# A change to a kernel

A Trainium2 kernel in raw Bass. Each change is traced through the code before it is run; then its result is given, and at the end why.

## The inputs

From the reference program:

~~~python
kernel_name = 'mk_sandwich_d2_jaxref_r8_0720e9'
~~~

The reference program's inputs, by name, type and shape:

~~~text
L0_attn_h: float32 [2, 512, 256]
L0_attn_wq: float32 [2048, 256]
L0_attn_bq: float32 [2048]
L0_attn_wk: float32 [2048, 256]
L0_attn_bk: float32 [2048]
L0_attn_wv: float32 [2048, 256]
L0_attn_bv: float32 [2048]
L0_attn_wo: float32 [256, 2048]
L0_attn_bo: float32 [256]
L0_attn_ln_g: float32 [256]
L0_attn_ln_b: float32 [256]
L0_ffn_gate_W_packed: int32 [2048, 128]
L0_ffn_gate_scales: float32 [2048, 8]
L0_ffn_up_W_packed: int32 [2048, 128]
L0_ffn_up_scales: float32 [2048, 8]
L0_ffn_down_W_packed: int32 [256, 1024]
L0_ffn_down_scales: float32 [256, 64]
L1_attn_W_qkv: float32 [768, 256]
L1_attn_W_out: float32 [256, 256]
L1_ffn_lut: float32 [16]
L1_ffn_gate_idx: int32 [688, 256]
L1_ffn_up_idx: int32 [688, 256]
L1_ffn_down_idx: int32 [256, 688]
~~~

## The kernel

This version passes the check below. Parts that the changes do not touch are left out, as marked.

~~~python
from contextlib import ExitStack
import concourse.bass as bass
from concourse import mybir
ALU = mybir.AluOpType
ACT = mybir.ActivationFunctionType
AX_X = mybir.AxisListType.X
F32 = mybir.dt.float32
F16 = mybir.dt.float16
BF16 = mybir.dt.bfloat16
FP8 = mybir.dt.float8e4
I32 = mybir.dt.int32
U16 = mybir.dt.uint16
U8 = mybir.dt.uint8
P = 128
B, S, D = 2, 512, 256
TPB = S // P
KC = D // P
HEADS, DK = 16, 128
HD = HEADS * DK
LN_EPS = 1e-5
MASKED = -1e30
X_SCALE = 16.0
W_SCALE = 256.0
P_SCALE = 64.0
UNITS = B * HEADS
TRI = TPB * (TPB + 1) // 2
W_COLS = 1024
W_PIECES = HEADS + 2
LOWS_AT = {-2: (1,), **{s: (s + 3,) for s in range(-1, HEADS - 1)}}
POOL_COLS = 3 * D
RESIDUAL_STEPS = {10: 0, 12: 1}
X0_NORM_AT = {2: (1, "nrm"), 7: (0, "xa"), 9: (1, "xa")}
BYTES_AT = tuple(range(UNITS - 6, UNITS - 2))
X0_TURN_AT = {4: 0, 5: 1}
MLP = 2048
M_TILES = MLP // P
NIBBLES = 2
Q_BLOCK = 32
Q_ROWS = Q_BLOCK // NIBBLES
Q_COLS = 512
Q_PIECES = 3 * MLP // Q_COLS
FP4_AS_FP8 = 64.0
DW = 1024
FT = D // P
ATT_SCALE = 16.0
CUM_EPS = 1e-9
OUT1_SCALE = (D // 16) ** -0.5
FFN_SCALE = 1 / W_SCALE
ATT1_SCALE = OUT1_SCALE / (ATT_SCALE * W_SCALE)
INTER = 688
I_TILES = -(-INTER // P)
LUT = 16
GU_COLS = KC * 2 * INTER
DOWN_COLS = I_TILES * D
HALF = P // 2
CHUNKS = tuple((c, min(512, GU_COLS - c)) for c in range(0, GU_COLS, 512)) + tuple(
    (GU_COLS + c, 512) for c in range(0, DOWN_COLS, 512))
LOOKUPS = 2 * len(CHUNKS)
LOOKUP_SLOTS = ((range(0, 4), 0), (range(9, 11), 8), (range(13, 16), 12))
SUMS = ((0, 0), (0, 1), (2, 0), (1, 1), (2, 1), (3, 0), (3, 1))
BY_ACT = ((0, 0), (0, 1), (1, 0), (2, 0))
COPIED = ((0, 0), (0, 1), (2, 0), (3, 0))
NORMS = ((0, 0), (0, 1), (1, 0), (2, 0), (1, 1), (2, 1), (3, 0), (3, 1))
TURNS = ((0, 0), (0, 1), (1, 0), (1, 1), (2, 0), (3, 0), (2, 1), (3, 1))
def sandwich(nc, x_in, per_head, bqT, bkT, bvT, bo, gT, bT, ropes, w1T, packed, scales, codes, lut, out):
    with ExitStack() as ctx:
        def sb(name, shape, dt):
            return ctx.enter_context(nc.sbuf_tensor(name, shape, dt))
        def sem(name):
            return ctx.enter_context(nc.semaphore(name))
        bank = [ctx.enter_context(nc.psum_tensor(f"bank{i}", [P, 512], F32)) for i in range(8)]
        acc_bank, row_bank, proj_bank, o_bank = bank[0:2], bank[2:6], bank[6], bank[7]
        S_bank, T_bank = row_bank[0:2], row_bank[2:4]
        x = sb("x", [P, B * TPB, D], F32)
        xa = sb("xa", [P, B * TPB, D], F32)
        nrm = sb("nrm", [P, B * TPB, D], F32)
        y = sb("y", [P, TPB, D], F32)
        stats = sb("stats", [P, TPB, 6], F32)
        mv = sb("mv", [P, TPB, 2], F32)
        mv0 = sb("mv0", [P, B, TPB, 2], F32)
        std0 = sb("std0", [P, 4, TPB], F32)
        rstd0 = sb("rstd0", [P, 4, TPB], F32)
        shift0 = sb("shift0", [P, 4, TPB], F32)
        eps_twice = sb("eps_twice", [P, 1], F32)
        std = sb("std", [P, TPB], F32)
        rstd = sb("rstd", [P, TPB], F32)
        shift = sb("shift", [P, TPB], F32)
        eps_ln = sb("eps_ln", [P, 1], F32)
        eps_ffn = sb("eps_ffn", [P, 1], F32)
        eps_out1 = sb("eps_out1", [P, 1], F32)
        unread = sb("unread", [P, 1], F32)
        xT = sb("xT", [P, 2, S], F32)
        stage = sb("stage", [P, 4, W_COLS], F32)
        xTh = sb("xTh", [P, KC, B * S], F16)
        xTl = sb("xTl", [P, KC, B * S], F16)
        identf = sb("identf", [P, P], F32)
        identb = sb("identb", [P, P], BF16)
        maskb = sb("maskb", [P, P], BF16)
        zerob = sb("zerob", [P, 512], BF16)
        w_all_h = sb("w_all_h", [P, HEADS, W_COLS], F16)
        w_all_l = sb("w_all_l", [P, HEADS, W_COLS], F16)
        wh, wl = ([a[:, 4 * i:4 * i + 4, :].rearrange("p h n -> p (h n)") for i in range(4)] for a in (w_all_h, w_all_l))
        bias_q = sb("bias_q", [P, HEADS], F32)
        bias_k = sb("bias_k", [P, HEADS], F32)
        bias_v = sb("bias_v", [P, HEADS], F32)
        bo_row = sb("bo_row", [P, D], F32)
        ln_g = sb("ln_g", [P, KC], F32)
        ln_b = sb("ln_b", [P, KC], F32)
        rope = sb("rope", [P, 2, S], F32)
        w1h = sb("w1h", [P, KC, DW], F16)
        w1l = sb("w1l", [P, KC, DW], F16)
        raw = stage[:, 0:2, :].rearrange("p i n -> p (i n)").bitcast(I32).rearrange("p (i n) -> p i n", n=Q_COLS)
        scl = stage[:, 2:4, :].rearrange("p i n -> p (i n)").rearrange("p (i n) -> p i n", n=Q_COLS)
        byte = xT[:, 0, :].bitcast(U8).rearrange("p (i n) -> p i n", n=Q_COLS)
        lut_row = sb("lut_row", [P, LUT], F32)
        w2dh = sb("w2dh", [P, DOWN_COLS], F16)
        w2dl = sb("w2dl", [P, DOWN_COLS], F16)
        lut_own = sb("lut_own", [P, LUT // 2], F32)
        lut_h = sb("lut_h", [P, LUT // 2], F16)
        lut_rest = sb("lut_rest", [P, LUT // 2], F32)
        entry = sb("entry", [P, LUT // 2], F32)
        twice = sb("twice", [P, HALF], F32)
        spread = sb("spread", [P, LUT // 2, P], F16)
        turned = sb("turned", [P, 2, 4, S], F32)
        rr = sb("rr", [P, 2, S], F32)
        qkh = sb("qkh", [P, 2, 2, S], F16)
        qkl = sb("qkl", [P, 2, 2, S], F16)
        vh = sb("vh", [P, 2, S], F16)
        vl = sb("vl", [P, 2, S], F16)
        rscaled = sb("rscaled", [P, 2, TPB], F32)
        nmax = sb("nmax", [P, 2, TPB], F32)
        psum_row = sb("psum_row", [P, 2, TPB], F32)
        rinv = sb("rinv", [P, 2, TPB], F32)
        parts = sb("parts", [P, 2 * TRI * P], F16)
        pT = sb("pT", [P, 2, TPB, 2, S], F16)
        oh = sb("oh", [P, 2, S], F16)
        ol = sb("ol", [P, 2, S], F16)
        gel = turned[:, 0, 0:2, :]
        inter = turned[:, 0, 2:4, :]
        spare = turned[:, 1, :, :]
        prob = pT[:, :, :, :, :].rearrange("p w k i n -> p (w k i n)").bitcast(F32).rearrange(
            "p (w k n) -> p w k n", w=2, n=S)
        row_parts = [parts[:, q * (q + 1) * P:(q + 1) * (q + 2) * P].rearrange("p (k i n) -> p k i n", i=2, n=P)
                     for q in range(TPB)]
        ih = [qkh[:, i, 0, :] for i in range(2)]
        il = [qkl[:, i, 0, :] for i in range(2)]
        G_bank, U_bank = S_bank, T_bank
        side_bank = bank[6:8]
        w32 = [rr, rope]
        bits = [prob[:, 0, i, :].bitcast(U8).rearrange("p (e n) -> p e n", n=Q_COLS) for i in range(NIBBLES)]
        idx = xa[:, :, :].rearrange("p t n -> p (t n)").bitcast(I32).rearrange("p (i n) -> p i n", n=512)
        idx16 = xT[:, 1, :].bitcast(F16).rearrange("p (i n) -> p i n", n=512)
        rope16 = spare[:, :, :].rearrange("p f s -> p (f s)").bitcast(F16).rearrange("p (e n) -> p e n", n=512)
        r16 = [a[:, :, :].rearrange("p w s -> p (w s)").bitcast(F16).rearrange("p (e n) -> p e n", n=512) for a in (rr, rope)]
        hot = [[rope16[:, e, :] for e in range(LUT // 2)], [r16[e // 4][:, e % 4, :] for e in range(LUT // 2)]]
        neg, expo, pos, phi = ([a] * (B * FT - 1) + [z] for a, z in (
            (prob[:, 0, 0:2, :], spare[:, 0:2, :]), (prob[:, 0, 2:4, :], spare[:, 2:4, :]),
            (prob[:, 1, 0:2, :], rr), (prob[:, 1, 2:4, :], rope)))
        kv, kv_sum, k_sum, num, den, att, ones = [stage[:, i // 2, i % 2 * 512:(i % 2 + 1) * 512] for i in range(7)]
        atth = [parts[:, i * S:(i + 1) * S] for i in range(FT)]
        attl = [parts[:, (FT + i) * S:(FT + i + 1) * S] for i in range(FT)]
        fh = [w.rearrange("p (c n) -> p c n", c=NIBBLES) for w in wh[0:3]]
        fl = [w.rearrange("p (c n) -> p c n", c=NIBBLES) for w in wl[0:3]]
        s_x = [sem("s_x0"), sem("s_x1")]
        s_small = sem("s_small")
        s_rope = sem("s_rope")
        s_bo = sem("s_bo")
        s_pT = [sem(f"s_pT{q}") for q in range(TPB)]
        g_wl = sem("g_wl")
        s_w = [sem(f"s_w{i}") for i in range(4)]
        s_out = sem("s_out")
        s_raw = [sem(f"s_raw{i}") for i in range(4)]
        s_idx = [sem(f"s_idx{i}") for i in range(4)]
        s_lut = sem("s_lut")
        d_bits = sem("d_bits")
        a_byte = sem("a_byte")
        a_fh = sem("a_fh")
        d_fl = sem("d_fl")
        g_w32 = sem("g_w32")
        d_lut = sem("d_lut")
        a_lut = sem("a_lut")
        a_idx16 = sem("a_idx16")
        d_hot = sem("d_hot")
        t_lut = sem("t_lut")
        a_w2 = sem("a_w2")
        g_twice = sem("g_twice")
        d_entry = sem("d_entry")
        t_gate = sem("t_gate")
        t_up = sem("t_up")
        t_down = sem("t_down")
        a_gelu = sem("a_gelu")
        d_inter = sem("d_inter")
        a_ih = sem("a_ih")
        g_il = sem("g_il")
        t_qkv = sem("t_qkv")
        d_neg = sem("d_neg")
        a_pos = sem("a_pos")
        a_expo = sem("a_expo")
        g_phi = sem("g_phi")
        d_kv = sem("d_kv")
        d_cum = sem("d_cum")
        g_num = sem("g_num")
        d_den = sem("d_den")
        d_att = sem("d_att")
        a_atth = sem("a_atth")
        g_attl = sem("g_attl")
        t_out1 = sem("t_out1")
        g_const = sem("g_const")
        g_ident = sem("g_ident")
        d_bn = sem("d_bn")
        d_var = sem("d_var")
        a_std = sem("a_std")
        d_rstd = sem("d_rstd")
        d_shift = sem("d_shift")
        a_y = sem("a_y")
        a_nrm = sem("a_nrm")
        d_bn0 = sem("d_bn0")
        d_var0 = sem("d_var0")
        a_std0 = sem("a_std0")
        d_rstd0 = sem("d_rstd0")
        d_nrm0 = sem("d_nrm0")
        a_nrm0 = sem("a_nrm0")
        a_xa = sem("a_xa")
        d_nrm = sem("d_nrm")
        d_vec = sem("d_vec")
        g_res = sem("g_res")
        t_xT = sem("t_xT")
        d_xT = sem("d_xT")
        a_xTh = sem("a_xTh")
        d_xTl = sem("d_xTl")
        a_wh = sem("a_wh")
        d_wl = sem("d_wl")
        t_proj = sem("t_proj")
        t_v = sem("t_v")
        t_S = sem("t_S")
        t_pv = sem("t_pv")
        t_op = sem("t_op")
        a_exp = sem("a_exp")
        a_ph = sem("a_ph")
        a_qkh = sem("a_qkh")
        a_vh = sem("a_vh")
        a_oh = sem("a_oh")
        d_max = sem("d_max")
        d_rope = sem("d_rope")
        d_pl = sem("d_pl")
        d_vl = sem("d_vl")
        a_rinv = sem("a_rinv")
        d_rinv = sem("d_rinv")
        d_ol = sem("d_ol")
        d_acc = sem("d_acc")
        d_y = sem("d_y")
        d_x = sem("d_x")
        d_x0 = sem("d_x0")
        g_rot = sem("g_rot")
        g_qkl = sem("g_qkl")
        x_tok = x_in.rearrange("b (t p) d -> p (b t) d", p=P)
        out_tok = out.rearrange("b (t p) d -> p (b t) d", p=P)
        w1_dram = w1T.rearrange("(c p) n -> p c n", p=P)
        def w_high(j):
            return w_all_h[:, j, :] if j < HEADS else w1h[:, j - HEADS, :]
        def w_low(j):
            return w_all_l[:, j, :] if j < HEADS else w1l[:, j - HEADS, :]
        def of_head(h, w, c=0):
            o = w * D + c * DK
            n = D if w == 3 else DK
            return [a[:, h, o:o + n] for a in (w_all_h, w_all_l)]
        def lows_before(j):
            return min(j, HEADS), max(j - 1, 0)
        def q_piece(j):
            c0 = j // 3 * Q_COLS
            return j % 3, slice(c0, c0 + Q_COLS)
        def lookup(s):
            c0, n = CHUNKS[s // 2]
            rows = slice(s % 2 * HALF, (s % 2 + 1) * HALF)
            if c0 < GU_COLS:
                return c0, n, rows, wh[3][rows, c0:c0 + n], wl[3][rows, c0:c0 + n]
            return c0, n, rows, w2dh[rows, c0 - GU_COLS:c0 - GU_COLS + n], w2dl[rows, c0 - GU_COLS:c0 - GU_COLS + n]
        def lookups_beside(m):
            for slots, first_lookup in LOOKUP_SLOTS:
                if m in slots:
                    s = first_lookup + 2 * (m - slots[0])
                    return s, s + 1
            return ()
        def unpack_beside(m):
            j = 3 * (m // 4 + 1) + m % 4
            return j if m % 4 < 3 and j < Q_PIECES else None
        def y_event(phase, b):
            k = NORMS.index((phase, b))
            return 2 * k - (b if phase == 3 else 0)
        def turn_bank(phase, b, c):
            return (proj_bank, S_bank[0])[c] if (phase, b) == (1, 0) else side_bank[c]
        def qkv_bank(n, w):
            return side_bank[(3 * (n % FT) + w) % 2]
        def i_rows(m):
            return min(P, INTER - m * P)
        block = ctx.enter_context(nc.Block())
        STEPS = range(-2, UNITS + 2)
        def there(u):
            return 0 <= u < UNITS
        def head(u):
            return u // HEADS, u % HEADS, u % 2
        @block.sync
        def _(sp):
            def load_x(b):
                sp.dma_start(x[:, b * TPB:(b + 1) * TPB, :], x_tok[:, b * TPB:(b + 1) * TPB, :]).then_inc(s_x[b], 16)
            def load_w(j):
                if j >= 4:
                    by_dve, by_pool = lows_before(j - 3)
                    if by_pool:
                        sp.wait_ge(g_wl, by_pool)
                    sp.wait_ge(d_wl, by_dve)
                src = per_head[j] if j < HEADS else w1_dram[:, j - HEADS, :]
                sp.dma_start(stage[:, j % 4, :], src).then_inc(s_w[j % 4], 16)
            def load_fp4(j):
                w, cols = q_piece(j)
                if j >= 4:
                    sp.wait_ge(g_w32, NIBBLES * (j - 3))
                sp.dma_start(raw[:, j % 4, :], packed[w, :, cols]).then_inc(s_raw[j % 4], 16)
                sp.dma_start(scl[:, j % 4, :], scales[w, :, cols]).then_inc(s_raw[j % 4], 16)
# ... lines 320 to 349 left out
                load_fp4(j)
            sp.wait_ge(d_acc, B)
            for s in range(LOOKUPS):
                if s >= 4:
                    sp.wait_ge(a_idx16, s - 3)
                c0, n, rows, _, _ = lookup(s)
                for h in range(2):
                    sp.dma_start(idx[h * HALF:(h + 1) * HALF, s % 4, 0:n], codes[rows, c0:c0 + n]).then_inc(s_idx[s % 4], 16)
            for b in range(B):
                sp.wait_ge(d_x, NORMS.index((3, b)))
                sp.dma_start(out_tok[:, b * TPB:(b + 1) * TPB, :], x[:, b * TPB:(b + 1) * TPB, :]).then_inc(s_out, 16)
            sp.wait_ge(s_out, 16 * B)
        @block.gpsimd
        def _(pool):
            pool.memset(identf[:, :], 0.0).then_inc(g_const, 1)
            pool.memset(identb[:, :], 0.0).then_inc(g_const, 1)
            pool.memset(maskb[:, :], 0.0).then_inc(g_const, 1)
            pool.memset(eps_ln[:, :], LN_EPS).then_inc(g_const, 1)
            pool.memset(eps_ffn[:, :], LN_EPS / FFN_SCALE ** 2).then_inc(g_const, 1)
            pool.memset(eps_out1[:, :], LN_EPS / ATT1_SCALE ** 2).then_inc(g_const, 1)
            pool.memset(zerob[:, :], 0.0).then_inc(g_const, 1)
            pool.memset(eps_twice[:, :], LN_EPS ** 2).then_inc(g_const, 1)
            pool.wait_ge(g_const, 8)
            for m in (identf, identb):
                pool.affine_select(out=m[:, :], in_=m[:, :], compare_op=ALU.not_equal, fill=1.0, base=0,
                                   pattern=[[-1, P]], channel_multiplier=1).then_inc(g_ident, 1)
            pool.affine_select(out=maskb[:, :], in_=maskb[:, :], compare_op=ALU.is_ge, fill=MASKED, base=0,
                               pattern=[[-1, P]], channel_multiplier=1).then_inc(g_ident, 1)
            pool.wait_ge(g_ident, 3)
            pool.tensor_tensor(twice[:, :], identf[:, 0:HALF], identf[:, HALF:P], ALU.add).then_inc(g_twice, 1)
            def low_w(j):
                pool.wait_ge(a_wh, j + 1)
                n = POOL_COLS if j < HEADS else W_COLS
                pool.tensor_tensor(w_low(j)[:, 0:n], stage[:, j % 4, 0:n], w_high(j)[:, 0:n], ALU.subtract).then_inc(g_wl, 1)
            def residual(b):
                pool.wait_ge(s_bo, 16)
                pool.wait_ge(a_xa, b + 1)
                for t in range(b * TPB, (b + 1) * TPB):
                    last = pool.tensor_tensor(xa[:, t, :], xa[:, t, :], bo_row[:, :], ALU.add)
                last.then_inc(g_res, 1)
            def rotate(u):
                b, h, p = head(u)
                low, high = slice(0, HALF), slice(HALF, P)
                cos_a, sin_a, cos_b, sin_b = (turned[:, p, i, :] for i in range(4))
                pool.wait_ge(d_rope, 2 * u + 2)
                if u:
                    pool.wait_ge(g_qkl, 2 * u)
                pieces = [j for k in range(-2, u - 1) for j in LOWS_AT.get(k, ())]
                pool.wait_ge(g_wl, len(pieces))
                if u - 2 in RESIDUAL_STEPS:
                    pool.wait_ge(g_res, RESIDUAL_STEPS[u - 2] + 1)
                for w, part in enumerate((low, high)):
                    pool.tensor_tensor(rr[low, w, :], cos_a[part], sin_b[part], ALU.subtract)
                    pool.tensor_tensor(rr[high, w, :], cos_b[part], sin_a[part], ALU.add).then_inc(g_rot, 1)
            def low_qk(u):
                b, h, p = head(u)
                pool.wait_ge(g_rot, 2 * u + 2)
                for w in range(2):
                    pool.wait_ge(a_qkh, 2 * u + w + 1)
                    pool.tensor_tensor(qkl[:, p, w, :], rr[:, w, :], qkh[:, p, w, :], ALU.subtract).then_inc(g_qkl, 1)
            def step(s):
                if there(s + 1):
                    rotate(s + 1)
                    low_qk(s + 1)
                for j in LOWS_AT.get(s, ()):
                    low_w(j)
                if s in RESIDUAL_STEPS:
                    residual(RESIDUAL_STEPS[s])
            def scaled(j):
                pool.wait_ge(d_bits, 2 * j + 2)
                if j >= 2:
                    pool.wait_ge(d_fl, NIBBLES * (j - 1))
                for c in range(NIBBLES):
                    code = bits[j % 2][:, c, :].bitcast(FP8)
                    pool.tensor_tensor(w32[j % 2][:, c, :], code, scl[:, j % 4, :], ALU.mult).then_inc(g_w32, 1)
            def low_inter(n, rows=P):
                pool.wait_ge(a_ih, n + 1)
                pool.tensor_tensor(il[n % 2][0:rows, :], inter[0:rows, n % 2, :], ih[n % 2][0:rows, :],
                                   ALU.subtract).then_inc(g_il, 1)
            def features(n):
                for w in range(2):
                    pool.wait_ge(a_expo, 2 * n + w + 1)
                    pool.tensor_tensor(phi[n][:, w, :], pos[n][:, w, :], expo[n][:, w, :], ALU.add).then_inc(g_phi, 1)
            def numerator(n):
                pool.wait_ge(d_cum, n + 1)
                pool.tensor_tensor(num, phi[n][:, 0, :], kv_sum, ALU.mult).then_inc(g_num, 1)
            def low_att(n):
                pool.wait_ge(a_atth, n + 1)
                pool.tensor_tensor(attl[n % FT], att, atth[n % FT], ALU.subtract).then_inc(g_attl, 1)
            for s in STEPS:
                step(s)
            pool.wait_ge(g_qkl, 2 * UNITS)
            for j in range(3):
                scaled(j)
            for m in range(M_TILES):
                low_inter(m)
                if unpack_beside(m):
                    scaled(unpack_beside(m))
            for m in range(M_TILES):
                low_inter(M_TILES + m)
                if m == 5:
                    features(0)
                if m == 6:
                    numerator(0)
                if m == 7:
                    low_att(0)
                    features(1)
                if m == 8:
                    numerator(1)
                if m == 9:
                    low_att(1)
            for m in range(I_TILES):
                if m == 2:
                    features(FT)
                if m == 4:
                    low_att(FT)
                if m == 5:
                    numerator(FT + 1)
                    low_att(FT + 1)
                low_inter(B * M_TILES + m, i_rows(m))
                if m == 3:
                    numerator(FT)
                    features(FT + 1)
            for m in range(I_TILES):
                low_inter(B * M_TILES + I_TILES + m, i_rows(m))
        @block.scalar
        def _(act):
            def std_of(event, eps=eps_ln):
                act.wait_ge(d_var, event + 1)
                act.activation(std[:, :], mv[:, :, 1], ACT.Sqrt, bias=eps[:, 0:1]).then_inc(a_std, 1)
            def std_y(phase, b):
                std_of(y_event(phase, b), eps_ln if (phase, b) in COPIED else eps_out1 if phase == 2 else eps_ffn)
            def std_x(phase, b):
                std_of(y_event(phase, b) + 1)
            for dst, src in ((ln_g, gT), (ln_b, bT), (bias_q, bqT), (bias_k, bkT), (bias_v, bvT)):
                act.dma_start(dst[:, :], src).then_inc(s_small, 16)
            act.dma_start(rope[:, :, :], ropes.rearrange("f p s -> p f s")).then_inc(s_rope, 16)
            act.wait_ge(g_const, 8)
            def std0_of(i, b, eps, scale=1.0):
                act.wait_ge(d_var0, b + 1)
                act.activation(std0[:, i, :], mv0[:, b, :, 1], ACT.Sqrt, bias=eps[:, 0:1], scale=scale).then_inc(a_std0, 1)
            def normal_x0(b, what):
                i = 1 if what == "nrm" else 2 + b
                dst, done = (nrm, a_nrm0) if what == "nrm" else (xa, a_xa)
                act.wait_ge(d_rstd0, 3)
                for t in range(TPB):
                    last = act.activation(dst[:, b * TPB + t, :], x[:, b * TPB + t, :], ACT.Identity,
                                          scale=rstd0[:, i, t:t + 1], bias=shift0[:, i, t:t + 1])
                last.then_inc(done, 1)
            def normal(dst, src):
                for t in range(TPB):
                    last = act.activation(dst[t], src[t], ACT.Identity, scale=rstd[:, t:t + 1], bias=shift[:, t:t + 1])
                return last
            def normal_y(phase, b):
                act.wait_ge(d_shift, 2 * BY_ACT.index((phase, b)) + 1)
                src = [y[:, t, :] if (phase, b) in COPIED else acc_bank[t // 2][:, t % 2 * D:t % 2 * D + D] for t in range(TPB)]
                normal([y[:, t, :] for t in range(TPB)], src).then_inc(a_y, 1)
            def normal_x(phase, b):
                act.wait_ge(d_shift, 2 * BY_ACT.index((phase, b)) + 2)
                normal([nrm[:, b * TPB + t, :] for t in range(TPB)], [x[:, b * TPB + t, :] for t in range(TPB)]).then_inc(a_nrm, 1)
            def high_xT0(b, cs=range(KC)):
                for c in cs:
                    act.wait_ge(d_xT, b * KC + c + 1)
                    act.activation(xTh[:, c, b * S:(b + 1) * S], xT[:, c, :], ACT.Copy).then_inc(a_xTh, 1)
            def high_w(j):
                act.wait_ge(s_w[j % 4], 16 * (j // 4 + 1))
                n = POOL_COLS if 0 < j < HEADS else W_COLS
                for cols in (slice(0, n), slice(n, W_COLS))[:1 if n == W_COLS else 2]:
                    last = act.activation(w_high(j)[:, cols], stage[:, j % 4, cols], ACT.Copy, scale=W_SCALE)
                if j:
                    last = act.activation(stage[:, j % 4, 0:n], stage[:, j % 4, 0:n], ACT.Copy, scale=W_SCALE)
                last.then_inc(a_wh, 1)
            def table(func):
                act.activation(unread[:, :], eps_ln[:, :], func)
# ... lines 524 to 532 left out
            def exp(u, q):
                b, h, p = head(u)
                row = row_bank[q][:, 0:(q + 1) * P]
                act.wait_ge(d_max, TPB * u + q + 1)
                act.activation(row, row, ACT.Exp, bias=nmax[:, p, q:q + 1],
                               accum_out=psum_row[:, p, q:q + 1]).then_inc(a_exp, 1)
# ... lines 539 to 548 left out
            def high_qk(u, w):
                b, h, p = head(u)
                act.wait_ge(g_rot, 2 * u + w + 1)
                if u >= 2:
                    act.wait_ge(t_S, TPB * (u - 1))
                act.activation(qkh[:, p, w, :], rr[:, w, :], ACT.Copy).then_inc(a_qkh, 1)
            def high_v(u):
                b, h, p = head(u)
                act.wait_ge(t_v, u + 1)
                act.activation(vh[:, p, :], o_bank[:, :], ACT.Copy, scale=1 / (X_SCALE * W_SCALE)).then_inc(a_vh, 1)
            def high_o(u):
                b, h, p = head(u)
                act.wait_ge(t_pv, u + 1)
                if u >= 2:
                    act.wait_ge(t_op, u - 1)
                act.activation(oh[:, p, :], o_bank[:, :], ACT.Identity, bias=bias_v[:, h:h + 1]).then_inc(a_oh, 1)
# ... lines 565 to 592 left out
            def to_bytes(j):
                act.wait_ge(s_raw[j % 4], 32 * (j // 4 + 1))
                if j >= 4:
                    act.wait_ge(d_bits, 2 * (j - 3))
                act.activation(byte[:, j % 4, :], raw[:, j % 4, :], ACT.Copy).then_inc(a_byte, 1)
            def spread_entry(e):
                act.wait_ge(d_lut, 3)
                act.wait_ge(g_twice, 1)
                act.activation(spread[:, e, 0:HALF], twice[:, :], ACT.Copy, scale=lut_own[:, e:e + 1])
                act.activation(spread[:, e, HALF:P], twice[:, :], ACT.Copy, scale=lut_rest[:, e:e + 1]).then_inc(a_lut, 1)
            def high_fp4(j):
                w, cols = q_piece(j)
                for c in range(NIBBLES):
                    act.wait_ge(g_w32, NIBBLES * j + c + 1)
                    act.activation(fh[w][:, c, cols], w32[j % 2][:, c, :], ACT.Copy, scale=W_SCALE * FP4_AS_FP8).then_inc(a_fh, 1)
            def high_xT(phase, b):
                for c in range(KC):
                    act.wait_ge(t_xT, TURNS.index((phase, b)) * KC + c + 1)
                    act.activation(xTh[:, c, b * S:(b + 1) * S], turn_bank(phase, b, c)[:, :], ACT.Copy, scale=X_SCALE).then_inc(a_xTh, 1)
            def to_idx16(s):
                n = CHUNKS[s // 2][1]
                act.wait_ge(s_idx[s % 4], 32 * (s // 4 + 1))
                if s >= 2:
                    act.wait_ge(d_hot, s - 1)
                act.activation(idx16[:, s % 2, 0:n], idx[:, s % 4, 0:n], ACT.Copy).then_inc(a_idx16, 1)
            def looked_up(s):
                c0, n, rows, w_h, w_l = lookup(s)
                act.wait_ge(t_lut, s + 1)
                act.activation(w_h, side_bank[1 - s % 2][0:HALF, 0:n], ACT.Copy)
                act.activation(w_l, side_bank[1 - s % 2][HALF:P, 0:n], ACT.Copy).then_inc(a_w2, 1)
# ... lines 623 to 642 left out
            def high_att(n):
                act.wait_ge(d_att, n + 1)
                if n >= FT:
                    act.wait_ge(t_out1, n // FT)
                act.activation(atth[n % FT], att, ACT.Copy).then_inc(a_atth, 1)
            act.wait_ge(d_vec, 5)
            for s in STEPS:
# ... lines 650 to 698 left out
            def beside_fourth(m):
                if m == 1:
                    std_y(3, 0)
# ... lines 702 to 740 left out
        def _(dve):
# ... lines 742 to 745 left out
            def spread_of(event, src):
                for t in range(TPB):
                    last = dve.bn_stats(stats[:, t, :], src[t])
                last.then_inc(d_bn, 1)
                dve.wait_ge(d_bn, event + 1)
                for t in range(TPB):
                    last = dve.bn_aggr(mv[:, t, :], stats[:, t, :])
                last.then_inc(d_var, 1)
            def rstd_of(event):
                dve.wait_ge(a_std, event + 1)
                dve.reciprocal(rstd[:, :], std[:, :]).then_inc(d_rstd, 1)
                dve.wait_ge(d_rstd, event + 1)
            def normalised(dst, src):
                for t in range(TPB):
                    last = dve.tensor_scalar(dst[t], src[t], mv[:, t, 0:1], rstd[:, t:t + 1], ALU.subtract, ALU.mult)
                return last
            def tile_spread(t0, src):
                for t in (t0, t0 + 1):
                    last = dve.bn_stats(stats[:, t, :], src[:, t, :])
                if t == TPB - 1:
                    last.then_inc(d_bn, 1)
            def gathered(event):
                dve.wait_ge(d_bn, event + 1)
                for t in range(TPB):
                    last = dve.bn_aggr(mv[:, t, :], stats[:, t, :])
                last.then_inc(d_var, 1)
            def shifted(event):
                rstd_of(event)
                dve.scalar_tensor_tensor(out=shift[:, :], in0=mv[:, :, 0], scalar=-1.0, in1=rstd[:, :],
                                         op0=ALU.mult, op1=ALU.mult).then_inc(d_shift, 1)
            def row_tiles(a, b):
                return [a[:, b * TPB + t, :] for t in range(TPB)]
            def spread0(b):
                dve.wait_ge(s_x[b], 16)
                for t in range(TPB):
                    last = dve.bn_stats(stats[:, t, :], x[:, b * TPB + t, :])
                last.then_inc(d_bn0, 1)
                dve.wait_ge(d_bn0, b + 1)
                for t in range(TPB):
                    last = dve.bn_aggr(mv0[:, b, t, :], stats[:, t, :])
                last.then_inc(d_var0, 1)
            def first_norm():
                dve.wait_ge(a_std0, 1)
                dve.reciprocal(rstd0[:, 0, :], std0[:, 0, :]).then_inc(d_rstd0, 1)
                dve.wait_ge(d_rstd0, 1)
                for t in range(TPB):
                    last = dve.tensor_scalar(nrm[:, t, :], x[:, t, :], mv0[:, 0, t, 0:1], rstd0[:, 0, t:t + 1],
                                             ALU.subtract, ALU.mult)
                last.then_inc(d_nrm0, 1)
            def other_norms():
                dve.wait_ge(a_std0, 4)
                dve.reciprocal(rstd0[:, 1:4, :], std0[:, 1:4, :]).then_inc(d_rstd0, 1)
                dve.wait_ge(d_rstd0, 2)
                for i, b in ((1, 1), (2, 0), (3, 1)):
                    last = dve.scalar_tensor_tensor(out=shift0[:, i, :], in0=mv0[:, b, :, 0], scalar=-1.0, in1=rstd0[:, i, :],
                                                    op0=ALU.mult, op1=ALU.mult)
                last.then_inc(d_rstd0, 1)
            def turned_x0(b, cs=range(KC)):
                for c in cs:
                    n = b * KC + c
                    dve.wait_ge(t_xT, n + 1)
                    dve.tensor_scalar(xT[:, c, :], (proj_bank if b else T_bank[c])[:, :], ln_g[:, c:c + 1], ln_b[:, c:c + 1],
                                      ALU.mult, ALU.add).then_inc(d_xT, 1)
            def low_xT0(b, cs=range(KC)):
                for c in cs:
                    dve.wait_ge(a_xTh, b * KC + c + 1)
                    dve.tensor_tensor(xTl[:, c, b * S:(b + 1) * S], xT[:, c, :], xTh[:, c, b * S:(b + 1) * S],
                                      ALU.subtract).then_inc(d_xTl, 1)
            def low_w(j):
                cols = slice(POOL_COLS if j else 0, W_COLS)
                dve.wait_ge(a_wh, j + 1)
                dve.scalar_tensor_tensor(out=w_low(j)[:, cols], in0=stage[:, j % 4, cols], scalar=W_SCALE,
                                         in1=w_high(j)[:, cols], op0=ALU.mult, op1=ALU.subtract).then_inc(d_wl, 1)
            def prepare(s):
                for j in LOWS_AT.get(s, ()):
                    if j < HEADS:
                        low_w(j)
# ... lines 823 to 826 left out
            for v, scale in ((ln_g, X_SCALE), (ln_b, X_SCALE), (bias_v, P_SCALE), (bias_q, X_SCALE * W_SCALE),
                             (bias_k, X_SCALE * W_SCALE)):
                dve.tensor_scalar(v[:, :], v[:, :], scale, None, ALU.mult).then_inc(d_vec, 1)
            dve.wait_ge(d_vec, 5)
            turned_x0(0)
# ... lines 832 to 843 left out
            def signed(j):
                r = byte[:, j % 4, :].bitcast(U16)
                low, high, sign = (bits[j % 2][:, i, :].bitcast(U16) for i in range(3))
                dve.wait_ge(d_bits, 2 * j + 1)
                dve.tensor_tensor(low, low, sign, ALU.bitwise_or)
                dve.scalar_tensor_tensor(out=high, in0=r, scalar=0x8080, in1=high,
                                         op0=ALU.bitwise_and, op1=ALU.bitwise_or).then_inc(d_bits, 1)
            def top(u, q):
                b, h, p = head(u)
                dve.wait_ge(t_S, TPB * u + q + 1)
                dve.tensor_reduce(nmax[:, p, q:q + 1], row_bank[q][:, 0:(q + 1) * P], AX_X, ALU.max,
                                  negate=True).then_inc(d_max, 1)
            def rotate(u, w):
# ... lines 857 to 861 left out
                dve.scalar_tensor_tensor(out=turned[:, p, 2 * w, :], in0=proj_bank[:, :], scalar=bias, in1=rope[:, 0, :],
                                         op0=ALU.add, op1=ALU.mult)
                dve.scalar_tensor_tensor(out=turned[:, p, 2 * w + 1, :], in0=proj_bank[:, :], scalar=bias, in1=rope[:, 1, :],
                                         op0=ALU.add, op1=ALU.mult).then_inc(d_rope, 1)
            def inverse(u):
                b, h, p = head(u)
                dve.wait_ge(a_exp, TPB * (u + 1))
                dve.reciprocal(rinv[:, p, :], psum_row[:, p, :]).then_inc(d_rinv, 1)
            def low_p(u, q):
                b, h, p = head(u)
                dve.wait_ge(a_ph, TPB * u + q + 1)
                dve.scalar_tensor_tensor(out=row_parts[q][:, :, 1, :],
                                         in0=row_bank[q][:, 0:(q + 1) * P].rearrange("p (k n) -> p k n", n=P),
                                         scalar=rscaled[:, p, q:q + 1], in1=row_parts[q][:, :, 0, :],
                                         op0=ALU.mult, op1=ALU.subtract).then_inc(d_pl, 1)
            def low_v(u):
                b, h, p = head(u)
                dve.wait_ge(a_vh, u + 1)
                dve.scalar_tensor_tensor(out=vl[:, p, :], in0=o_bank[:, :], scalar=1 / (X_SCALE * W_SCALE), in1=vh[:, p, :],
                                         op0=ALU.mult, op1=ALU.subtract).then_inc(d_vl, 1)
            def low_o(u):
                b, h, p = head(u)
                dve.wait_ge(a_oh, u + 1)
                dve.scalar_tensor_tensor(out=ol[:, p, :], in0=o_bank[:, :], scalar=bias_v[:, h:h + 1], in1=oh[:, p, :],
                                         op0=ALU.add, op1=ALU.subtract).then_inc(d_ol, 1)
# ... lines 887 to 932 left out
            def row_tile(banks, t):
                return banks[t // 2][:, t % 2 * D:t % 2 * D + D]
            def block_out(phase, b):
                if (phase, b) not in COPIED:
                    return [row_tile(side_bank if phase == 2 else acc_bank, t) for t in range(TPB)]
                src = nrm if (phase, b) == (3, 0) else y
                return [src[:, t, :] for t in range(TPB)]
            def take_sums(phase, b, banks, scale):
                for t, dst in enumerate(block_out(phase, b)):
                    if phase:
                        last = dve.tensor_scalar(dst, row_tile(banks, t), scale, None, ALU.mult)
                    else:
                        last = dve.scalar_tensor_tensor(out=dst, in0=row_tile(banks, t), scalar=scale,
                                                        in1=xa[:, b * TPB + t, :], op0=ALU.mult, op1=ALU.add)
                last.then_inc(d_acc, 1)
                dve.wait_ge(d_acc, SUMS.index((phase, b)) + 1)
            def add(phase, b):
                k = NORMS.index((phase, b))
                rstd_of(y_event(phase, b))
                last = normalised([y[:, t, :] for t in range(TPB)], block_out(phase, b))
                if (phase, b) in COPIED:
                    last.then_inc(d_y, 1)
                    dve.wait_ge(d_y, 1)
                else:
                    last.then_inc(d_acc, 1)
                    dve.wait_ge(d_acc, SUMS.index((phase, b)) + 1)
                rows = x[:, b * TPB:(b + 1) * TPB, :]
                dve.tensor_tensor(rows, rows, y[:, :, :], ALU.add).then_inc(d_x, 1)
            def added(phase, b):
                dve.wait_ge(a_y, BY_ACT.index((phase, b)) + 1)
                rows = x[:, b * TPB:(b + 1) * TPB, :]
                dve.tensor_tensor(rows, rows, y[:, :, :], ALU.add).then_inc(d_x, 1)
            def spread_of_x(phase, b):
                dve.wait_ge(d_x, NORMS.index((phase, b)))
                spread_of(y_event(phase, b) + 1, row_tiles(x, b))
            def norm(phase, b):
                rstd_of(y_event(phase, b) + 1)
                normalised(row_tiles(nrm, b), row_tiles(x, b)).then_inc(d_nrm, 1)
            def attention_sums(b):
                dve.wait_ge(t_op, HEADS * (b + 1))
                dve.wait_ge(g_res, b + 1)
                take_sums(0, b, acc_bank, 1 / (P_SCALE * W_SCALE))
            def low_fp4(j):
                w, cols = q_piece(j)
                for c in range(NIBBLES):
                    dve.wait_ge(a_fh, NIBBLES * j + c + 1)
                    dve.scalar_tensor_tensor(out=fl[w][:, c, cols], in0=w32[j % 2][:, c, :], scalar=W_SCALE * FP4_AS_FP8,
                                             in1=fh[w][:, c, cols], op0=ALU.mult, op1=ALU.subtract).then_inc(d_fl, 1)
            def low_xT(phase, b):
                for c in range(KC):
                    dve.wait_ge(a_xTh, TURNS.index((phase, b)) * KC + c + 1)
                    dve.scalar_tensor_tensor(out=xTl[:, c, b * S:(b + 1) * S], in0=turn_bank(phase, b, c)[:, :], scalar=X_SCALE,
                                             in1=xTh[:, c, b * S:(b + 1) * S],
                                             op0=ALU.mult, op1=ALU.subtract).then_inc(d_xTl, 1)
            def lut_halves():
                dve.wait_ge(s_lut, 16)
                dve.wait_ge(g_twice, 1)
                for h in range(2):
                    rows = slice(h * HALF, (h + 1) * HALF)
                    last = dve.tensor_scalar(lut_own[rows, :], lut_row[rows, h:LUT:2], W_SCALE, None, ALU.mult)
                last.then_inc(d_lut, 1)
                dve.wait_ge(d_lut, 1)
                dve.tensor_copy(lut_h[:, :], lut_own[:, :]).then_inc(d_lut, 1)
                dve.wait_ge(d_lut, 2)
                dve.tensor_tensor(lut_rest[:, :], lut_own[:, :], lut_h[:, :], ALU.subtract).then_inc(d_lut, 1)
            def entries_hit(s):
                n = CHUNKS[s // 2][1]
                dve.wait_ge(a_idx16, s + 1)
                if s >= 2:
                    dve.wait_ge(t_lut, s - 1)
                for e in range(LUT // 2):
                    last = dve.tensor_scalar(hot[s % 2][e][:, 0:n], idx16[:, s % 2, 0:n], entry[:, e:e + 1], None, ALU.is_equal)
                last.then_inc(d_hot, 1)
            def product_of(n, rows=P):
                dve.wait_ge(a_gelu, n + 1)
                dve.wait_ge(t_up, n + 1)
                if n >= 2:
                    dve.wait_ge(g_il, n - 1)
                dve.scalar_tensor_tensor(out=inter[0:rows, n % 2, :], in0=U_bank[n % 2][0:rows, :],
                                         scalar=1 / (X_SCALE * W_SCALE), in1=gel[0:rows, n % 2, :],
                                         op0=ALU.mult, op1=ALU.mult).then_inc(d_inter, 1)
            def negatives(n):
                for w in range(2):
                    dve.wait_ge(a_pos, 2 * n + w + 1)
                    dve.tensor_scalar(neg[n][:, w, :], qkv_bank(n, w)[:, :], 0.0, None, ALU.min).then_inc(d_neg, 1)
            def denominator(n):
                dve.wait_ge(g_phi, 2 * n + 2)
                dve.tensor_tensor_scan(k_sum, ones, phi[n][:, 1, :], 0.0, ALU.mult, ALU.add).then_inc(d_den, 1)
                dve.wait_ge(d_den, 4 * n + 1)
                if n:
                    dve.wait_ge(d_att, n)
                dve.tensor_tensor(den, phi[n][:, 0, :], k_sum, ALU.mult).then_inc(d_den, 1)
                dve.wait_ge(d_den, 4 * n + 2)
                dve.tensor_scalar(den, den, CUM_EPS, None, ALU.add).then_inc(d_den, 1)
                dve.wait_ge(d_den, 4 * n + 3)
                dve.reciprocal(den, den).then_inc(d_den, 1)
            def weighted(n):
                dve.wait_ge(t_qkv, 3 * n + 3)
                dve.wait_ge(g_phi, 2 * n + 2)
                dve.scalar_tensor_tensor(out=kv, in0=qkv_bank(n, 2)[:, :], scalar=ATT_SCALE / (X_SCALE * W_SCALE),
                                         in1=phi[n][:, 1, :], op0=ALU.mult, op1=ALU.mult).then_inc(d_kv, 1)
                dve.wait_ge(d_kv, n + 1)
                if n:
                    dve.wait_ge(g_num, n)
                dve.tensor_tensor_scan(kv_sum, ones, kv, 0.0, ALU.mult, ALU.add).then_inc(d_cum, 1)
            def attend(n):
                dve.wait_ge(d_den, 4 * n + 4)
                dve.wait_ge(g_num, n + 1)
                if n:
                    dve.wait_ge(g_attl, n)
                dve.tensor_tensor(att, num, den, ALU.mult).then_inc(d_att, 1)
            for s in STEPS:
                step(s)
                if s == UNITS - 1:
                    dve.wait_ge(t_pv, UNITS - 1)
                    unpacked(0)
                    signed(0)
                if s == UNITS:
                    unpacked(1)
                    signed(1)
                    low_fp4(0)
                    low_xT(1, 0)
            low_fp4(1)
            unpacked(2)
            signed(2)
            attention_sums(1)
            spread_of(y_event(0, 1), block_out(0, 1))
            for m in range(M_TILES):
                product_of(m)
                if m == 0:
                    low_fp4(2)
                if m == 3:
                    shifted(y_event(0, 1))
                if m == 5:
                    added(0, 1)
                if m == 7:
                    spread_of_x(0, 1)
                if m == 10:
                    shifted(y_event(0, 1) + 1)
                if unpack_beside(m):
                    unpacked(unpack_beside(m))
                    signed(unpack_beside(m))
                if m and unpack_beside(m - 1):
                    low_fp4(unpack_beside(m - 1))
                if m == 12:
                    dve.memset(ones, 1.0)
                if m == 13:
                    low_xT(1, 1)
                if m >= M_TILES - 2:
                    entries_hit(m - (M_TILES - 2))
            for m in range(M_TILES):
                product_of(M_TILES + m)
                if m == 8:
                    weighted(1)
                for s in lookups_beside(m + 1):
                    entries_hit(s)
                if m == 0:
                    dve.wait_ge(t_down, M_TILES)
                    spread_of(y_event(1, 0), block_out(1, 0))
                    shifted(y_event(1, 0))
                if m == 1:
                    added(1, 0)
                    spread_of_x(1, 0)
                if m == 2:
                    shifted(y_event(1, 0) + 1)
                if m == 4:
                    low_xT(2, 0)
                if m == 5:
                    negatives(0)
                if m == 6:
                    weighted(0)
                    denominator(0)
                    attend(0)
                if m == 7:
                    negatives(1)
                if m == 8:
                    denominator(1)
                    attend(1)
                if m == 11:
                    dve.wait_ge(t_out1, 1)
                    take_sums(2, 0, side_bank, ATT1_SCALE)
                    spread_of(y_event(2, 0), block_out(2, 0))
                if m == 12:
                    shifted(y_event(2, 0))
                if m == 13:
                    added(2, 0)
                    spread_of_x(2, 0)
                if m == 14:
                    shifted(y_event(2, 0) + 1)
                if m == 15:
                    low_xT(3, 0)
            dve.wait_ge(t_down, B * M_TILES)
            spread_of(y_event(1, 1), block_out(1, 1))
            for m in range(I_TILES):
                if m == 2:
                    low_xT(2, 1)
                if m == 5:
                    denominator(FT + 1)
                    attend(FT + 1)
                product_of(B * M_TILES + m, i_rows(m))
                if m == 0:
                    add(1, 1)
                    spread_of_x(1, 1)
                    norm(1, 1)
                if m == 2:
                    negatives(FT)
                if m == 3:
                    weighted(FT)
                    negatives(FT + 1)
                    denominator(FT)
                    attend(FT)
                if m == 4:
                    weighted(FT + 1)
            dve.wait_ge(t_out1, B)
            spread_of(y_event(2, 1), block_out(2, 1))
            add(2, 1)
            spread_of_x(2, 1)
            norm(2, 1)
            dve.wait_ge(t_down, B * M_TILES + I_TILES)
            take_sums(3, 0, acc_bank, FFN_SCALE)
            low_xT(3, 1)
            for m in range(I_TILES):
                product_of(B * M_TILES + I_TILES + m, i_rows(m))
                if m == 0:
                    spread_of(y_event(3, 0), block_out(3, 0))
                if m == 1:
                    add(3, 0)
            dve.wait_ge(t_down, B * M_TILES + B * I_TILES)
            spread_of(y_event(3, 1), block_out(3, 1))
            add(3, 1)
        @block.tensor
        def _(pe):
            def product(dst, lhs, rhs, start, stop, skip=False):
                terms = ((lhs[0], rhs[0]), (lhs[0], rhs[1]), (lhs[1], rhs[0]))
                for i, (l, r) in enumerate(terms):
                    last = pe.matmul(dst, l, r, start=start and i == 0, stop=stop and i == 2, skip_group_check=skip)
                return last
# ... lines 1170 to 1180 left out
            def keep_warm(n):
                with pe.Fori(0, n):
                    for _ in range(4):
                        pe.matmul(S_bank[1][:, :], identb[:, :], zerob[:, :], start=True, stop=True)
# ... lines 1185 to 1188 left out
            def lows_done(j):
                by_dve, by_pool = lows_before(j + 1)
                if by_pool:
                    pe.wait_ge(g_wl, by_pool)
                pe.wait_ge(d_wl, by_dve)
# ... lines 1194 to 1240 left out
            def out_project(u):
                b, h, p = head(u)
                pe.wait_ge(d_ol, u + 1)
                for t in range(TPB):
                    os_ = [a[:, p, t * P:(t + 1) * P] for a in (oh, ol)]
                    ws = of_head(h, 3)
                    last = product(acc_bank[t // 2][:, t % 2 * D:t % 2 * D + D], os_, ws, False, False, skip=True)
                last.then_inc(t_op, 1)
# ... lines 1249 to 1272 left out
            def open_sums():
                for a in acc_bank:
                    pe.matmul(a[:, :], identb[:, :], zerob[:, :], start=True, stop=False, skip_group_check=True)
# ... lines 1276 to 1287 left out
            def x_parts(b, c):
                return [a[:, c, b * S:(b + 1) * S] for a in (xTh, xTl)]
            def even_odd(c):
                return slice(c, D, NIBBLES)
            def halves(c):
                return slice(c * P, (c + 1) * P)
# ... lines 1294 to 1323 left out
            def out_project1(b):
                pe.wait_ge(g_attl, FT * (b + 1))
                for t in range(TPB):
                    for f in range(FT):
                        parts = [a[f][:, t * P:(t + 1) * P] for a in (atth, attl)]
                        ws = [a[:, f, 3 * D:4 * D] for a in (w1h, w1l)]
                        last = product(side_bank[t // 2][:, t % 2 * D:t % 2 * D + D], parts, ws, f == 0, f == FT - 1)
                last.then_inc(t_out1, 1)
# ... lines 1332 to 1359 left out
            def row_tile(t):
                return acc_bank[t // 2][:, t % 2 * D:t % 2 * D + D]
            def fp4_weights(b):
                def weights(w, m, c):
                    if b == 0 and m % 4 == 0 and c == 0:
                        pe.wait_ge(d_fl, NIBBLES * (m // 4 * 3 + w + 1))
                    if w < 2:
                        return [f[w][:, c, m * P:(m + 1) * P] for f in (fh, fl)]
                    return [f[2][:, m % NIBBLES, m // NIBBLES * D:(m // NIBBLES + 1) * D] for f in (fh, fl)]
                return weights
            def table_weights(w, m, c):
                if w < 2:
                    o = (c * 2 + w) * INTER + m * P
                    return [a[:, o:o + i_rows(m)] for a in (wh[3], wl[3])]
                return [a[0:i_rows(m), m * D:(m + 1) * D] for a in (w2dh, w2dl)]
            def beside_first(k):
                if k == 26:
                    turn_norm(1, 1, even_odd)
# ... lines 1378 to 1391 left out
            def beside_third(k):
                if k == 4:
                    turn_norm(2, 1, halves)
                for i, slot in enumerate((5, 5, 7, 7, 7, 9)):
                    if k == slot:
                        project1(1, i)
# ... lines 1398 to 1433 left out
def kernel(**inputs):
# ... lines 1435 to 1443 left out
    def by_half(q, k):
        halves = np.stack([a.reshape(HEADS, NIBBLES, DK // NIBBLES, -1) for a in (q, k)], axis=2)
        return halves[:, 0].reshape(HD, -1), halves[:, 1].reshape(HD, -1)
    w_first, w_second = by_half(a["L0_attn_wq"], a["L0_attn_wk"])
    def of_heads(w):
        return w.T.reshape(KC, P, HEADS, DK).transpose(2, 1, 0, 3).reshape(HEADS, P, D)
# ... lines 1450 to 1452 left out
    def by_hidden(w):
        rows = w.shape[0]
        return w.reshape(rows, MLP // (NIBBLES * P), P, NIBBLES).transpose(0, 1, 3, 2).reshape(rows, MLP)
    def by_row(w, rows):
        return w.reshape(-1, rows, w.shape[1]).transpose(1, 0, 2).reshape(rows, -1)
# ... lines 1458 to 1476 left out
    args = [nc.dram_tensor(k, v.shape, mybir.dt.from_np(v.dtype), kind="ExternalInput").ap() for k, v in arrays.items()]
    args.append(nc.dram_tensor("out", (B, S, D), F32, kind="ExternalOutput").ap())
# ... lines 1479 to 1481 left out
~~~

## The check

Each version is built for the chip and then run in the instruction-level simulator with its race detector on. The run must end, and the outputs must be finite and agree with the reference within bounds. A version can fail by a data race, a semaphore race, a deadlock, NaN or inf, wrong values, a read of memory that it has not written, or a refusal by the build. The simulator fills memory that was never written with NaN and refuses most reads of bytes that still belong to an earlier tile. The race detector takes semaphore waits and drains, with what follows from them, as order. Queue order serves between TensorE's matmuls and transposes, except in the row-tile case below; on another engine it does not order a compute instruction's write after an earlier compute instruction's read, whatever the distance. It also counts as data races, when nothing orders them, two engines on one PSUM bank and 32-partition quadrant, reads included; two matmuls from different row tiles of one tiling mode into one bank and quadrant; and two Pool instructions in which different Q7 cores both read or both write the same 16 partitions, the cores being counted from each operand's start partition. A wait on an engine's compute instruction covers its earlier compute instructions. Most reads of SBUF or PSUM bytes last written under another tensor's name are refused, padding included.

## Change 1, to the kernel above

~~~diff
--- before.py
+++ after.py
@@ -156,7 +156,7 @@
         neg, expo, pos, phi = ([a] * (B * FT - 1) + [z] for a, z in (
             (prob[:, 0, 0:2, :], spare[:, 0:2, :]), (prob[:, 0, 2:4, :], spare[:, 2:4, :]),
             (prob[:, 1, 0:2, :], rr), (prob[:, 1, 2:4, :], rope)))
-        kv, kv_sum, k_sum, num, den, att, ones = [stage[:, i // 2, i % 2 * 512:(i % 2 + 1) * 512] for i in range(7)]
+        kv, kv_sum, k_sum, num, den, att, ones, minus_ones = [stage[:, i // 2, i % 2 * 512:(i % 2 + 1) * 512] for i in range(8)]
         atth = [parts[:, i * S:(i + 1) * S] for i in range(FT)]
         attl = [parts[:, (FT + i) * S:(FT + i + 1) * S] for i in range(FT)]
         fh = [w.rearrange("p (c n) -> p c n", c=NIBBLES) for w in wh[0:3]]
@@ -200,6 +200,7 @@
         d_kv = sem("d_kv")
         d_cum = sem("d_cum")
         g_num = sem("g_num")
+        g_inv = sem("g_inv")
         d_den = sem("d_den")
         d_att = sem("d_att")
         a_atth = sem("a_atth")
@@ -433,6 +434,8 @@
             def numerator(n):
                 pool.wait_ge(d_cum, n + 1)
                 pool.tensor_tensor(num, phi[n][:, 0, :], kv_sum, ALU.mult).then_inc(g_num, 1)
+                pool.wait_ge(d_den, 3 * n + 3)
+                pool.tensor_tensor(den, den, minus_ones, ALU.pow).then_inc(g_inv, 1)
             def low_att(n):
                 pool.wait_ge(a_atth, n + 1)
                 pool.tensor_tensor(attl[n % FT], att, atth[n % FT], ALU.subtract).then_inc(g_attl, 1)
@@ -1018,14 +1021,12 @@
             def denominator(n):
                 dve.wait_ge(g_phi, 2 * n + 2)
                 dve.tensor_tensor_scan(k_sum, ones, phi[n][:, 1, :], 0.0, ALU.mult, ALU.add).then_inc(d_den, 1)
-                dve.wait_ge(d_den, 4 * n + 1)
+                dve.wait_ge(d_den, 3 * n + 1)
                 if n:
                     dve.wait_ge(d_att, n)
                 dve.tensor_tensor(den, phi[n][:, 0, :], k_sum, ALU.mult).then_inc(d_den, 1)
-                dve.wait_ge(d_den, 4 * n + 2)
+                dve.wait_ge(d_den, 3 * n + 2)
                 dve.tensor_scalar(den, den, CUM_EPS, None, ALU.add).then_inc(d_den, 1)
-                dve.wait_ge(d_den, 4 * n + 3)
-                dve.reciprocal(den, den).then_inc(d_den, 1)
             def weighted(n):
                 dve.wait_ge(t_qkv, 3 * n + 3)
                 dve.wait_ge(g_phi, 2 * n + 2)
@@ -1036,7 +1037,7 @@
                     dve.wait_ge(g_num, n)
                 dve.tensor_tensor_scan(kv_sum, ones, kv, 0.0, ALU.mult, ALU.add).then_inc(d_cum, 1)
             def attend(n):
-                dve.wait_ge(d_den, 4 * n + 4)
+                dve.wait_ge(g_inv, n + 1)
                 dve.wait_ge(g_num, n + 1)
                 if n:
                     dve.wait_ge(g_attl, n)
@@ -1076,6 +1077,7 @@
                     low_fp4(unpack_beside(m - 1))
                 if m == 12:
                     dve.memset(ones, 1.0)
+                    dve.memset(minus_ones, -1.0)
                 if m == 13:
                     low_xT(1, 1)
                 if m >= M_TILES - 2:
~~~

### Trace

1. Hunks in order.
 - The `stage` views grow from seven to eight. `minus_ones` is i=7, i.e. `stage[:, 3, 512:1024]`, shape [128, 512] F32.
 - A new semaphore `g_inv` is added.
 - Pool's `numerator(n)` gains a wait `d_den >= 3n+3` and an in-place `den = pow(den, minus_ones)` that increments `g_inv`.
 - DVE's `denominator(n)` loses its wait on the third step and its reciprocal. Its `d_den` stride becomes 3.
 - `attend(n)` waits `g_inv >= n+1` in place of `d_den >= 4n+4`.
 - DVE memsets `minus_ones` to -1.0 at m == 12 of the first MLP loop.

2. Who else owns `stage[:, 3, 512:1024]`? `scl` views `stage[:, 2:4, :]` as four blocks of 512, so this block is `scl[:, 3, :]`. Pieces j = 3, 7 and 11 use it, and `Q_PIECES` = 3·2048/512 = 12. `ones` is `scl[:, 2, :]`, last used by j = 10. The new view is therefore released one piece later than the old one, and the memset position needs its own check.
 - `unpack_beside`: m = 0, 1, 2 → 3, 4, 5; m = 4, 5, 6 → 6, 7, 8; m = 8, 9, 10 → 9, 10, 11.
 - Pool runs `scaled(11)` in its m = 10 trip and reads `scl[:, 3, :]`. Its second increment brings `g_w32` to 24.
 - ACT's `high_fp4(11)` waits `g_w32 >= 2·11+1+1 = 24` and then brings `a_fh` to 24.
 - DVE at m = 11 runs `low_fp4(unpack_beside(10))` = `low_fp4(11)`, which waits `a_fh >= 24`.
 - The memset stands at m = 12, behind that wait. The chain Pool read → `g_w32` → ACT → `a_fh` → DVE closes the write-after-read.
 - The DMA that filled `scl[:, 3, :]` for j = 11 increments `s_raw[3]` with its partner. `to_bytes(11)` waits for 32·3 = 96, both DMAs of all three pieces, and the products above depend on that. No piece past j = 11 exists, so no later DMA in `load_fp4` reaches the block.

3. Are the bytes written under the same name before Pool reads them? The memset writes all 512 columns and 128 partitions of `stage`. Pool's first read follows `d_den >= 3`, a DVE increment far behind the memset in DVE order, and a wait on an engine's compute instruction covers its earlier compute instructions. The two adjacent memsets hit disjoint columns.

4. Semaphore values of `d_den`. Three increments remain per call: scan, multiply and add.
 - n=0: DVE waits 1, 2; Pool waits 3.
 - n=1: DVE waits 4, 5; Pool waits 6.
 - n=3: DVE waits 10, 11; Pool waits 12, the final total.
 All increments come from DVE, and each printed wait matches its own stage. The printed waits with stride 4 are all changed. `exponents`, `project1` and others are partly left out, so whether they wait on `d_den` cannot be read.

5. Removed wait: `d_den >= 4n+3` stood before the reciprocal. Does the in-place chain still hold? Pool's wait 3n+3 covers the tensor_scalar write of `den` before the pow reads and overwrites it. Then `attend` waits `g_inv >= n+1`, so it reads the inverse. The next `denominator(n+1)` writes `den` only after that same `g_inv` wait in DVE order, and also after `d_att >= n+1` for attend's read. No access to `den` is loose.

6. `num` and `kv_sum`: numerator(n) still waits `d_cum >= n+1`, and weighted(n) stands behind attend(n-1) on DVE, so attend's read of `num` is covered. `kv_sum` is overwritten only after `g_num >= n`. `g_num` is still incremented before the new wait, so those consumers are not held by it.

7. Can Pool now block in a cycle? n=0: DVE m=6 runs product_of(22), weighted(0), denominator(0), attend(0). Pool m=6 runs low_inter(22), numerator(0). denominator(0) needs `g_phi >= 2`, from features(0) in Pool's m=5. `d_den` reaches 3 without anything later on Pool, pow follows, and attend(0) then proceeds.

8. n=1: DVE at m=8 does product_of(24), weighted(1), entries_hit(8), entries_hit(9), then denominator(1). Pool therefore waits for `d_den >= 6` across two lookups. entries_hit(9) needs `a_idx16 >= 10` and `t_lut >= 8`. Does either need something Pool now delays? Pool's next work is low_inter(25), which waits `a_ih >= 26`. That depends on DVE's product_of(25), behind m=8 anyway. So no Pool result formerly available before denominator(1) is lost. weighted(1) wants `g_num >= 1`, already given by n=0, and `g_phi >= 4`, from features(1) at Pool m=7. This one holds despite the longer stall.

9. n=2: DVE m=3 runs weighted(2), negatives(3), denominator(2), attend(2) after product_of(35). Pool m=3 does low_inter(35), numerator(2), features(3), so features(3) is now delayed behind `d_den >= 9`. negatives(3) waits `a_pos >= 7` and 8. Might `a_pos` 8 need features(3)? That would require ACT's positive part for w=1 to wait on `g_phi` 7, yet pos[3] is `rr` and phi[3] is `rope`, different buffers. The ACT and PE lines that form it are left out, and the printed lines show no such need. denominator(2) itself wants `g_phi >= 6` and `d_att >= 2`, both earlier. weighted(3), which wants `g_phi >= 8`, comes only at m=4.

10. n=3: DVE m=5 runs denominator(3) and attend(3) before product_of(37). Pool m=5 runs numerator(3), low_att(3), then low_inter(37). `d_cum` 4 comes from DVE m=4, `g_phi` 8 from features(3), `g_attl` 3 from Pool's low_att(2) at m=4. `d_den` 12 follows, then `g_inv` 4, attend, `a_atth` 4 and low_att(3).

11. Operand legality. The pow takes two SBUF inputs and an SBUF output, all F32 [128, 512] from partition 0, so the rule that GpSimd cannot touch PSUM is met. Each Q7 core keeps to its 16 partitions in both Pool instructions, and `den` was not written by the preceding Pool instruction. The Trainium skill does not say whether a tensor_tensor on Pool accepts `ALU.pow`; this remains the open point at build.

12. Values: `phi` is positive part plus exponential of the negative part, non-negative, so `den` is at least about 1e-9. A base above zero to the power -1 is finite, at most about 1e9, and equals the reciprocal up to rounding. A zero base is excluded by the `CUM_EPS` add, which precedes the third increment.

13. Weighing: no certain fault was found. The riskiest new access is the memset of `minus_ones` over `scl[:, 3, :]`, closed by `dve.wait_ge(a_fh, NIBBLES * j + c + 1)` in low_fp4(11) at m = 11. Remaining doubt is acceptance of pow on Pool, then an unseen wait in the omitted ACT or PE lines. The forecast is a pass.

Verdict before the run: it passes the check (chance of passing: 82 in 100).

### Result

The version passed the check.

## Why change 1 passed

A near version was refused by the build:

~~~text
AssertionError: tensor_tensor on nc.gpsimd: divide with in0 dt.float32, in1 dt.float32 and out dt.float32 has no Pool-engine datapath: with a floating-point out the Pool engine runs only pow, or add, subtract and mult on floating-point inputs (neuron-cc: NCC_IBIR766 "the Pool engine only supports pow/add/subtract/mult for float TensorTensor", or NCC_IXCG966 / NCC_IXCG083 when in0 is a 32- or 64-bit integer); use nc.vector.tensor_tensor
  line 1479, in kernel: sandwich(nc, *args)
  line 362, in sandwich: @block.gpsimd
  line 453, in _: numerator(0)
  line 435, in numerator: pool.tensor_tensor(num, phi[n][:, 0, :], kv_sum, ALU.divide).then_inc(g_num, 1)
~~~

From that version to this one (the hunks that bear on the fault; one other is left out):

~~~diff
--- before.py
+++ after.py
@@ -157,5 +157,5 @@
             (prob[:, 0, 0:2, :], spare[:, 0:2, :]), (prob[:, 0, 2:4, :], spare[:, 2:4, :]),
             (prob[:, 1, 0:2, :], rr), (prob[:, 1, 2:4, :], rope)))
-        kv, kv_sum, k_sum, num, den, att, ones = [stage[:, i // 2, i % 2 * 512:(i % 2 + 1) * 512] for i in range(7)]
+        kv, kv_sum, k_sum, num, den, att, ones, minus_ones = [stage[:, i // 2, i % 2 * 512:(i % 2 + 1) * 512] for i in range(8)]
         atth = [parts[:, i * S:(i + 1) * S] for i in range(FT)]
         attl = [parts[:, (FT + i) * S:(FT + i + 1) * S] for i in range(FT)]
@@ -433,5 +434,7 @@
             def numerator(n):
                 pool.wait_ge(d_cum, n + 1)
-                pool.tensor_tensor(num, phi[n][:, 0, :], kv_sum, ALU.divide).then_inc(g_num, 1)
+                pool.tensor_tensor(num, phi[n][:, 0, :], kv_sum, ALU.mult).then_inc(g_num, 1)
+                pool.wait_ge(d_den, 3 * n + 3)
+                pool.tensor_tensor(den, den, minus_ones, ALU.pow).then_inc(g_inv, 1)
             def low_att(n):
                 pool.wait_ge(a_atth, n + 1)
@@ -1019,12 +1022,10 @@
                 dve.wait_ge(g_phi, 2 * n + 2)
                 dve.tensor_tensor_scan(k_sum, ones, phi[n][:, 1, :], 0.0, ALU.mult, ALU.add).then_inc(d_den, 1)
-                dve.wait_ge(d_den, 4 * n + 1)
+                dve.wait_ge(d_den, 3 * n + 1)
                 if n:
                     dve.wait_ge(d_att, n)
                 dve.tensor_tensor(den, phi[n][:, 0, :], k_sum, ALU.mult).then_inc(d_den, 1)
-                dve.wait_ge(d_den, 4 * n + 2)
+                dve.wait_ge(d_den, 3 * n + 2)
                 dve.tensor_scalar(den, den, CUM_EPS, None, ALU.add).then_inc(d_den, 1)
-                dve.wait_ge(d_den, 4 * n + 3)
-                dve.reciprocal(den, den).then_inc(d_den, 1)
             def weighted(n):
                 dve.wait_ge(t_qkv, 3 * n + 3)
@@ -1037,5 +1038,5 @@
                 dve.tensor_tensor_scan(kv_sum, ones, kv, 0.0, ALU.mult, ALU.add).then_inc(d_cum, 1)
             def attend(n):
-                dve.wait_ge(d_den, 4 * n + 4)
+                dve.wait_ge(g_inv, n + 1)
                 dve.wait_ge(g_num, n + 1)
                 if n:
@@ -1077,4 +1078,5 @@
                 if m == 12:
                     dve.memset(ones, 1.0)
+                    dve.memset(minus_ones, -1.0)
                 if m == 13:
                     low_xT(1, 1)
~~~

The point most likely to break was the operator given to `pool.tensor_tensor`. The near version had `pool.tensor_tensor(num, phi[n][:, 0, :], kv_sum, ALU.divide)`. The builder refused it, naming that line: with a floating-point output the Pool engine runs only pow, or add, subtract and mult on floating-point inputs. This rule comes from the message. The refusal came while building, so the near version's values were not run.

The passing version keeps `ALU.mult` for `num` and inverts with `pool.tensor_tensor(den, den, minus_ones, ALU.pow)`. All its operands are F32 in SBUF, so both calls are on the allowed list.

Order holds from the code. `pool.wait_ge(d_den, 3 * n + 3)` puts the pow after the `CUM_EPS` add, and `dve.wait_ge(g_inv, n + 1)` puts `attend` after the pow.

The exponent tile lies over `scl[:, 3, :]`. Piece 11 is its last user. `low_fp4(11)` at m = 11 waits for `a_fh` at 24, which follows Pool's read, so `dve.memset(minus_ones, -1.0)` at m = 12 is safe.

On a chip. No chip run of this version is shown, and a pass in the simulator leaves that open.

The trace in hindsight. The forecast was right. Steps 2, 4, 5 and 7 to 10 carry the memory, count and deadlock argument, and their numbers recount correctly.

Step 11 met the deciding question and left it open: "whether a tensor_tensor on Pool accepts `ALU.pow`". The message and the pass settle it as accepted.

Step 2 rests partly on `unpacked`, left out, for the link from `to_bytes(11)` to `d_bits`. Step 4 leaves other `d_den` waits open and step 9 the unseen lines behind `a_pos`; the pass supports both. Step 12 infers `phi`'s form from partly unseen lines and guesses that pow "equals the reciprocal up to rounding"; the run shows only agreement within the check's bounds.

To carry over. When float elementwise work moves to Pool's `tensor_tensor`, check the operator against the builder's list (pow, add, subtract, mult) before tracing order. Then check that the new constant tile is filled only after the last reader of the bytes it aliases.
